# Startup of the layernorm and value phase: input loads moved to the sync queue, input weights staged in fp32 and cast on two engines, shorter Newton step, regrouped value matmuls

A Trainium2 kernel in raw Bass for eight cores, reviewed for correctness before it was run.

## The reference

~~~python
import numpy as np
import jax
import jax.numpy as jnp
def _softmax(x, axis=-1):
    return jax.nn.softmax(x, axis=axis)
def _gelu(x):
    return jax.nn.gelu(x, approximate=True)
def _silu(x):
    return jax.nn.silu(x)
def _sigmoid(x):
    return jax.nn.sigmoid(x)
def _layernorm(x, axis=-1, eps=1e-5):
    m = jnp.mean(x, axis=axis, keepdims=True)
    v = jnp.var(x, axis=axis, keepdims=True)
    return (x - m) / jnp.sqrt(v + eps)
def _scatter_add(tgt, idx, src, axis=0):
    return tgt.at[idx].add(src)
def _segment_sum(src, seg, n):
    return jax.ops.segment_sum(src, seg, n)
kernel_name = 'mk_prb_d1_jaxref_1024_ac2e21'
def setup_inputs(seed: int = 0):
    np.random.seed(seed)
    _w = jnp.asarray
    def _L0_attn_setup():
        import math
        import jax, jax.numpy as jnp
        import numpy as np
        NUM_HEADS = 8
        ATTN_STD = np.array([1.0, 2.0, 4.0, 8.0, 1.0, 2.0, 4.0, 8.0], dtype=np.float32)
        ATTN_OFFSET = np.array([-1.0, -2.0, -4.0, -8.0, -1.0, -2.0, -4.0, -8.0], dtype=np.float32)
        def _gaussian_attn_weights(qlen, dtype):
            stds = jnp.asarray(ATTN_STD, dtype=dtype)[:, None, None]
            offs = jnp.asarray(ATTN_OFFSET, dtype=dtype)[:, None, None]
            q = jnp.arange(qlen, dtype=dtype)[None, :, None]
            k = jnp.arange(qlen, dtype=dtype)[None, None, :]
            dist = k - q - offs
            inv_norm = 1.0 / (stds * math.sqrt(2.0 * math.pi))
            return inv_norm * jnp.exp(-0.5 * (dist / stds) ** 2)
        key = jax.random.key(seed)
        k1, k2, k3 = jax.random.split(key, 3)
        B, L, D = (2, 2048, 1024)
        values = jax.random.normal(k1, (B, L, D), dtype=jnp.float32)
        input_weights = 0.02 * jax.random.normal(k2, (D, D), dtype=jnp.float32)
        output_weight = 0.02 * jax.random.normal(k3, (D, D), dtype=jnp.float32)
        return {'values': values, 'input_weights': input_weights, 'output_weight': output_weight}
    _L0_attn_in = _L0_attn_setup()
    def _L0_ffn_setup():
        import jax, jax.numpy as jnp
        import numpy as np
        B, S, D = (4, 2048, 1024)
        N_EXPERTS, EXPERT_SIZE = (16, 256)
        WIDTH = N_EXPERTS * EXPERT_SIZE
        key = jax.random.key(seed)
        k_x, k_w1, k_w2, k_g = jax.random.split(key, 4)
        x = jax.random.normal(k_x, (B, S, D), dtype=jnp.float32)
        w1 = jax.random.normal(k_w1, (D, WIDTH), dtype=jnp.float32) / np.sqrt(D).astype(np.float32)
        b1 = jnp.zeros((WIDTH,), dtype=jnp.float32)
        w2 = jax.random.normal(k_w2, (WIDTH, D), dtype=jnp.float32) / np.sqrt(WIDTH).astype(np.float32)
        b2 = jnp.zeros((D,), dtype=jnp.float32)
        return {'x': x, 'w1': w1, 'b1': b1, 'w2': w2, 'b2': b2}
    _L0_ffn_in = _L0_ffn_setup()
    _d = {
        "L0_attn_values": _L0_attn_in["values"],
        "L0_attn_input_weights": _L0_attn_in["input_weights"],
        "L0_attn_output_weight": _L0_attn_in["output_weight"],
        "L0_ffn_w1": _L0_ffn_in["w1"],
        "L0_ffn_b1": _L0_ffn_in["b1"],
        "L0_ffn_w2": _L0_ffn_in["w2"],
        "L0_ffn_b2": _L0_ffn_in["b2"],
    }
    _x0 = _d["L0_attn_values"]
    _d["L0_attn_values"] = jax.random.normal(jax.random.fold_in(jax.random.key(seed), 1), (4, 4096, 1024), dtype=_x0.dtype)
    del _x0
    return _d
def reference(L0_attn_values, L0_attn_input_weights, L0_attn_output_weight, L0_ffn_w1, L0_ffn_b1, L0_ffn_w2, L0_ffn_b2):
    def _L0_attn_ref(values, input_weights, output_weight):
        import math
        import jax, jax.numpy as jnp
        import numpy as np
        NUM_HEADS = 8
        ATTN_STD = np.array([1.0, 2.0, 4.0, 8.0, 1.0, 2.0, 4.0, 8.0], dtype=np.float32)
        ATTN_OFFSET = np.array([-1.0, -2.0, -4.0, -8.0, -1.0, -2.0, -4.0, -8.0], dtype=np.float32)
        def _gaussian_attn_weights(qlen, dtype):
            stds = jnp.asarray(ATTN_STD, dtype=dtype)[:, None, None]
            offs = jnp.asarray(ATTN_OFFSET, dtype=dtype)[:, None, None]
            q = jnp.arange(qlen, dtype=dtype)[None, :, None]
            k = jnp.arange(qlen, dtype=dtype)[None, None, :]
            dist = k - q - offs
            inv_norm = 1.0 / (stds * math.sqrt(2.0 * math.pi))
            return inv_norm * jnp.exp(-0.5 * (dist / stds) ** 2)
        B, L, D = values.shape
        H = NUM_HEADS
        pd = D // H
        v = values @ input_weights.T
        v = v.reshape(B, L, H, pd).transpose(0, 2, 1, 3)
        probs = _gaussian_attn_weights(L, values.dtype)
        attended = jnp.einsum('hqk,bhkd->bhqd', probs, v)
        attended = attended.transpose(0, 2, 1, 3).reshape(B, L, D)
        return attended @ output_weight.T
    def _L0_ffn_ref(x, w1, b1, w2, b2):
        import jax, jax.numpy as jnp
        import numpy as np
        B, S, D = (4, 2048, 1024)
        N_EXPERTS, EXPERT_SIZE = (16, 256)
        WIDTH = N_EXPERTS * EXPERT_SIZE
        h = jax.nn.relu(jnp.einsum('bsd,dw->bsw', x, w1) + b1)
        return jnp.einsum('bsw,wd->bsd', h, w2) + b2
    x = L0_attn_values
    xn = _layernorm(x, axis=-1)
    x = x + _L0_attn_ref(xn, L0_attn_input_weights, L0_attn_output_weight) + _L0_ffn_ref(xn, L0_ffn_w1, L0_ffn_b1, L0_ffn_w2, L0_ffn_b2)
    return x
~~~

## The kernel before

This version passed the check below.

~~~python
import math
import numpy as np
import concourse.bass as bass
import concourse.mybir as mybir
from concourse.bass_utils import run_bass_kernel_spmd
F32 = mybir.dt.float32
BF16 = mybir.dt.bfloat16
AF = mybir.ActivationFunctionType
ALU = mybir.AluOpType
B, S, D, WID, NH = 4, 4096, 1024, 4096, 8
EPS = 1e-5
OWN = 2048
NT = 17
TOK = NT * 128
NO = 16
STD = [1.0, 2.0, 4.0, 8.0]
OFF = [-1.0, -2.0, -4.0, -8.0]
REACH = [16, 30, 62, 124]
PCOL = [128 + 2 * r for r in REACH]
POFF = [sum(PCOL[:k]) for k in range(4)]
GW = PCOL[3]
BASE = 16512
ACC_AT = 0
XN_AT = ACC_AT + 16 * 4096
WIN_AT = XN_AT + 8 * TOK * 2
V_AT = WIN_AT + 16384
ATT_AT = V_AT + NT * 2048
WOUT_AT = ATT_AT + 32768
MISC_AT = WOUT_AT + 16384
NPIECE = 4
PW = WID // NPIECE
PB = PW // 128
VORDER = [(0, 0, 256), (1, 0, 256), (0, 256, 256), (1, 256, 256), (2, 0, 256), (2, 256, 256),
          (0, 512, 256), (1, 512, 256), (2, 512, 256), (3, 0, 256), (3, 256, 256), (3, 512, 256),
          (0, 768, 256), (1, 768, 256), (2, 768, 256), (3, 768, 256)]
XT = 9
NP = 5
NSLOT = 6
VORDER += [(t, gq * 512, 512) for t in range(4, NT) for gq in range(2)]
NF2 = 32 * NPIECE + 1
def out_group(g2):
    if g2 >= NF2 - 2:
        return NO - 1, 512 + 256 * (g2 - (NF2 - 2)), 256
    o, gq = divmod(g2 % 32, 2)
    return o, gq * 512, 512
ROOT_BEHIND = {16: 7, 17: 8, 19: 9, 20: 10, 21: 11, 22: 12, 23: 13, 25: 14, 26: 15, 27: 16}
def groups_of(t):
    return max(i for i, g in enumerate(VORDER) if g[0] <= t) + 1
def build_nc():
    nc = bass.Bass("TRN2", target_bir_lowering=False)
    xp = nc.dram_tensor("xp", [TOK, D], F32, kind="ExternalInput").ap()
    w1 = nc.dram_tensor("w1", [D, WID], F32, kind="ExternalInput").ap()
    w2 = nc.dram_tensor("w2", [WID, D], F32, kind="ExternalInput").ap()
    wint = nc.dram_tensor("wint", [4, 2, 128, 1024], F32, kind="ExternalInput").ap()
    woutt = nc.dram_tensor("woutt", [D, D], F32, kind="ExternalInput").ap()
    small = nc.dram_tensor("small", [128, 36], F32, kind="ExternalInput").ap()
    b2t = nc.dram_tensor("b2t", [128, D], F32, kind="ExternalInput").ap()
    out = nc.dram_tensor("out", [OWN, D], F32, kind="ExternalOutput").ap()
    def at(name, cols, dt, off):
        return nc.alloc_sbuf_tensor_at(name, [128, cols], dt, offset=BASE + off).ap()
    acc = [at(f"acc{i}", 1024, F32, ACC_AT + i * 4096) for i in range(NO)]
    xn = at("xn", 8 * TOK, BF16, XN_AT)
    win_sb = at("win_sb", 8192, BF16, WIN_AT)
    vt = at("vt", NT * 1024, BF16, V_AT)
    att = at("att", 8 * OWN, BF16, ATT_AT)
    wout_sb = at("wout_sb", 8192, BF16, WOUT_AT)
    xntm = [at(f"xntm{i}", 1024, BF16, ATT_AT + (0, 2048, 4096, 6144, 28672, 30720)[i]) for i in range(NSLOT)]
    g0 = at("g0", GW, F32, ATT_AT + 8192)
    psq = [at(f"psq{k}", PCOL[k], F32, ATT_AT + 12288 + k * 1536) for k in range(4)]
    xh = at("xh", 1024, F32, ATT_AT + 24576)
    w1p = [at(f"w1p{i}", 8 * PW, BF16, (WIN_AT, V_AT + 16384)[i]) for i in range(2)]
    w2p = [at(f"w2p{i}", PB * 1024, BF16, (V_AT, ATT_AT + 16384)[i]) for i in range(2)]
    hid = [at(f"hid{i}", PB * 512, BF16, ATT_AT + i * 8192) for i in range(2)]
    b2_sb = at("b2_sb", 1024, F32, MISC_AT)
    prob = at("prob", sum(PCOL), BF16, MISC_AT + 4096)
    id_sb = at("id_sb", 128, BF16, MISC_AT + 6144)
    small_sb = at("small_sb", 36, F32, MISC_AT + 6400)
    one_sb = at("one_sb", 1, F32, MISC_AT + 7680)
    eps_sb = at("eps_sb", 1, F32, MISC_AT + 7744)
    lninv = at("lninv", 4, F32, MISC_AT + 7776)
    pre_sb = at("pre_sb", 1, F32, MISC_AT + 7712)
    st6 = [at(f"st6{i}", 12, F32, MISC_AT + 6592 + i * 64) for i in range(2)]
    mv = at("mv", 2 * NT, F32, MISC_AT + 6720)
    ve = at("ve", NT, F32, MISC_AT + 6880)
    rs = at("rs", NT, F32, MISC_AT + 6976)
    nw = at("nw", NT, F32, MISC_AT + 7072)
    i0 = at("i0", 128, F32, MISC_AT + 7168)
    def xin(t):
        return acc[t] if t < NO else xh
    pb = [nc.alloc_psum_tensor(f"pb{i}", [128, 512], F32).ap() for i in range(8)]
    ptr = [pb[6 + i].bitcast(BF16) for i in range(2)]
    sem = nc.alloc_semaphore
    s_x = [sem(f"s_x{i}") for i in range(NT)]
    s_i0, s_id, s_one, s_small, s_b2 = sem("s_i0"), sem("s_id"), sem("s_one"), sem("s_small"), sem("s_b2")
    s_win = [sem(f"s_win{i}") for i in range(4)]
    s_wout = sem("s_wout")
    s_w1 = [sem(f"s_w1{i}") for i in range(2)]
    s_w2 = [sem(f"s_w2{i}") for i in range(2)]
    s_iota, s_prob, s_step = sem("s_iota"), sem("s_prob"), sem("s_step")
    s_var, s_r0, s_root, s_xn = sem("s_var"), sem("s_r0"), sem("s_root"), sem("s_xn")
    s_xt, s_xfm = sem("s_xt"), sem("s_xfm")
    s_xd = [sem(f"s_xd{t}") for t in range(XT, NT)]
    s_vmm, s_vev = sem("s_vmm"), sem("s_vev")
    s_amm, s_ata, s_atd = sem("s_amm"), sem("s_ata"), sem("s_atd")
    s_omm, s_xb, s_y = sem("s_omm"), sem("s_xb"), sem("s_y")
    s_f1, s_relu, s_f2, s_fin = sem("s_f1"), sem("s_relu"), sem("s_f2"), sem("s_fin")
    s_o = sem("s_o")
    with nc.Block() as block:
        @block.sync
        def _(sync):
            sync.dma_start(xin(0)[:, :], xp[0:128, :]).then_inc(s_x[0], 16)
            sync.wait_ge(s_x[6], 16)
            sync.dma_start(small_sb[:, :], small[:, :]).then_inc(s_small, 16)
            sync.wait_ge(s_x[NT - 1], 16)
            for t in range(XT, NT):
                sync.wait_ge(s_xn, t + 1)
                sync.dma_start_transpose(
                    xn.rearrange("p (c n) -> p c n", c=8)[:, :, t * 128:(t + 1) * 128],
                    xntm[t % NSLOT][:, :]).then_inc(s_xd[t - XT], 16)
            sync.wait_ge(s_wout, 16)
            sync.dma_start(b2_sb[:, :], b2t[:, :]).then_inc(s_b2, 16)
            for g2 in range(32 * (NPIECE - 1), NF2):
                o, col, n = out_group(g2)
                sync.wait_ge(s_fin, g2 + 1)
                sync.dma_start(out[o * 128:(o + 1) * 128, col:col + n],
                               acc[o][:, col:col + n]).then_inc(s_o, 16)
            sync.wait_ge(s_o, 16 * (NF2 - 32 * (NPIECE - 1)))
            sync.nop()
        @block.gpsimd
        def _(g):
            def load_x(t):
                g.dma_start(xin(t)[:, :], xp[t * 128:(t + 1) * 128, :]).then_inc(s_x[t], 16)
            def load_win(q):
                g.dma_start(win_sb.rearrange("p (q h n) -> p q h n", q=4, h=2)[:, q, :, :],
                            wint[q].rearrange("h p n -> p h n")).then_inc(s_win[q], 16)
            load_x(1)
            load_win(0)
            g.iota(i0[:, :], pattern=[[-1, 128]], base=0, channel_multiplier=1,
                   allow_small_or_imprecise_dtypes=True).then_inc(s_i0, 1)
            load_x(2)
            load_win(1)
            load_x(3)
            load_win(2)
            load_x(4)
            load_win(3)
            for t in range(5, NT):
                load_x(t)
            g.iota(g0[:, :], pattern=[[-1, GW]], base=REACH[3], channel_multiplier=1,
                   allow_small_or_imprecise_dtypes=True).then_inc(s_iota, 1)
            def root(t):
                r, q, ve1 = rs[:, t:t + 1], nw[:, t:t + 1], ve[:, t:t + 1]
                g.wait_ge(s_r0, t + 1)
                done = 4 * (t - NP)
                g.tensor_scalar(ve1, mv[:, 2 * t + 1:2 * t + 2], float(np.float32(EPS)), None,
                                op0=ALU.add).then_inc(s_step, 1)
                g.tensor_tensor(q, r, r, op=ALU.mult).then_inc(s_step, 1)
                g.wait_ge(s_step, done + 2)
                g.tensor_tensor(q, q, ve1, op=ALU.mult).then_inc(s_step, 1)
                g.wait_ge(s_step, done + 3)
                g.tensor_scalar(q, q, -0.5, 1.5, op0=ALU.mult, op1=ALU.add).then_inc(s_step, 1)
                g.wait_ge(s_step, done + 4)
                g.tensor_tensor(r, r, q, op=ALU.mult).then_inc(s_root, 1)
            for t in range(NP, NT):
                root(t)
            g.wait_ge(s_xd[NT - 1 - XT], 16)
            g.dma_start(wout_sb.rearrange("p (c n) -> p c n", c=8),
                        woutt.rearrange("(c p) n -> p c n", p=128)).then_inc(s_wout, 16)
            def load_w1(p):
                g.dma_start(
                    w1p[p % 2].rearrange("p (c n) -> p c n", c=8),
                    w1.rearrange("(c p) n -> p c n", p=128)[:, :, p * PW:(p + 1) * PW]
                ).then_inc(s_w1[p % 2], 16)
            def load_w2(p):
                g.dma_start(
                    w2p[p % 2].rearrange("p (c n) -> p c n", c=PB),
                    w2.rearrange("(c p) n -> p c n", p=128)[:, p * PB:(p + 1) * PB, :]
                ).then_inc(s_w2[p % 2], 16)
            g.wait_ge(s_amm, 24)
            load_w1(0)
            g.wait_ge(s_amm, 32)
            load_w2(0)
            g.wait_ge(s_b2, 16)
            for o in range(NO):
                g.wait_ge(s_y, 2 * (o + 1))
                g.tensor_tensor(acc[o][:, :], acc[o][:, :], b2_sb[:, :], op=ALU.add).then_inc(s_xb, 1)
            g.wait_ge(s_omm, 32)
            load_w1(1)
            load_w2(1)
            for p in range(2, NPIECE):
                g.wait_ge(s_f1, 4 * PB * (p - 1))
                load_w1(p)
                g.wait_ge(s_f2, 32 * (p - 1))
                load_w2(p)
        @block.tensor
        def _(pe):
            def transposes(t):
                pe.wait_ge(s_xn, t + 1)
                if t >= 2:
                    pe.wait_ge(s_xfm, t - 1)
                for dc in range(8):
                    mm = pe.transpose(ptr[t % 2][:, dc * 128:(dc + 1) * 128],
                                      xntm[t % NSLOT][:, dc * 128:(dc + 1) * 128], id_sb[:, :])
                mm.then_inc(s_xt, 1)
            def values(i):
                t, col, n = VORDER[i]
                q, nq = col // 256, n // 256
                if t < XT:
                    pe.wait_ge(s_xfm, t + 1)
                else:
                    pe.wait_ge(s_xd[t - XT], 16)
                if t == 0:
                    pe.wait_ge(s_win[q], 16)
                if i >= 4:
                    pe.wait_ge(s_vev, i - 3)
                for dc in range(8):
                    mm = pe.matmul(
                        pb[i % 4][:, 0:n],
                        xn[:, dc * TOK + t * 128:dc * TOK + (t + 1) * 128],
                        win_sb.rearrange("p (q c n) -> p q c n", q=4, c=8)[:, q:q + nq, dc, :],
                        start=(dc == 0), stop=(dc == 7))
                mm.then_inc(s_vmm, 1)
            def attend(c):
                pe.wait_ge(s_vev, groups_of(4 * c + 4))
                if c == 0:
                    pe.wait_ge(s_prob, 4)
                for h in range(NH):
                    a = 8 * c + h
                    k, r = h % 4, REACH[h % 4]
                    if a >= 4:
                        pe.wait_ge(s_ata if a % 2 == 0 else s_atd, a // 2 - 1)
                    tiles = [t for t in range(4 * c - 1, 4 * c + 5) if t >= 0]
                    for t in tiles:
                        left = 128 * t - r
                        lo, hi = max(512 * c, left), min(512 * c + 512, left + PCOL[k])
                        mm = pe.matmul(
                            pb[4 + a % 4][:, lo - 512 * c:hi - 512 * c],
                            vt[:, t * 1024 + h * 128:t * 1024 + (h + 1) * 128],
                            prob[:, POFF[k] + lo - left:POFF[k] + hi - left],
                            start=(t == tiles[0]), stop=(t == tiles[-1]), skip_group_check=True)
                    mm.then_inc(s_amm, 1)
            def project(c):
                pe.wait_ge(s_ata, 4 * (c + 1))
                pe.wait_ge(s_atd, 4 * (c + 1))
                if c == 0:
                    pe.wait_ge(s_wout, 16)
                    pe.wait_ge(s_vev, len(VORDER))
                for og in range(8 * c, 8 * c + 8):
                    o, gq = divmod(og, 2)
                    if og >= 4:
                        pe.wait_ge(s_y, og - 3)
                    for h in range(NH):
                        mm = pe.matmul(
                            pb[og % 4][:, :],
                            att[:, h * OWN + o * 128:h * OWN + (o + 1) * 128],
                            wout_sb[:, h * 1024 + gq * 512:h * 1024 + (gq + 1) * 512],
                            start=(h == 0), stop=(h == 7))
                    mm.then_inc(s_omm, 1)
            def widen(p, c):
                for b in range(PB):
                    g1 = (4 * p + c) * PB + b
                    if g1 == 0:
                        pe.wait_ge(s_ata, 16)
                        pe.wait_ge(s_atd, 16)
                    if g1 >= 4:
                        pe.wait_ge(s_relu, g1 - 3)
                    if c == 0 and b == 0:
                        pe.wait_ge(s_w1[p % 2], 16 * (p // 2 + 1))
                    for dc in range(8):
                        col = dc * PW + b * 128
                        mm = pe.matmul(
                            pb[4 + g1 % 4][:, :], w1p[p % 2][:, col:col + 128],
                            xn[:, dc * TOK + c * 512:dc * TOK + (c + 1) * 512],
                            start=(dc == 0), stop=(dc == 7))
                    mm.then_inc(s_f1, 1)
            def narrow(p, c):
                i = 4 * p + c
                pe.wait_ge(s_relu, PB * (i + 1))
                if c == 0:
                    pe.wait_ge(s_w2[p % 2], 16 * (p // 2 + 1))
                for g2 in range(8 * i, NF2 if i == 4 * NPIECE - 1 else 8 * i + 8):
                    o, col, n = out_group(g2)
                    tt = o % 4
                    if g2 == 0:
                        pe.wait_ge(s_y, 32)
                    if g2 >= 4:
                        pe.wait_ge(s_fin, g2 - 3)
                    for b in range(PB):
                        mm = pe.matmul(
                            pb[g2 % 4][:, 0:n],
                            hid[i % 2][:, b * 512 + tt * 128:b * 512 + (tt + 1) * 128],
                            w2p[p % 2][:, b * 1024 + col:b * 1024 + col + n],
                            start=(b == 0), stop=(b == PB - 1))
                    mm.then_inc(s_f2, 1)
            def warm(n):
                for _ in range(n):
                    pe.matmul(pb[5][:, 0:128], id_sb[:, :], id_sb[:, :], start=True, stop=True)
            pe.wait_ge(s_id, 1)
            warm(44)
            transposes(0)
            warm(36)
            values(0)
            transposes(1)
            warm(14)
            values(1)
            warm(14)
            values(2)
            transposes(2)
            for i in range(3, 7):
                values(i)
            transposes(3)
            for i in range(7, 12):
                values(i)
            transposes(4)
            for i in range(12, 16):
                values(i)
            for t in range(4, NT):
                values(2 * t + 8)
                if t + 1 < XT:
                    transposes(t + 1)
                values(2 * t + 9)
            attend(0)
            attend(1)
            attend(2)
            project(0)
            attend(3)
            project(1)
            project(2)
            project(3)
            widen(0, 0)
            for i in range(4 * NPIECE):
                if i + 1 < 4 * NPIECE:
                    widen(*divmod(i + 1, 4))
                narrow(*divmod(i, 4))
        @block.vector
        def _(v):
            def stats(t):
                v.wait_ge(s_x[t], 16)
                v.bn_stats(st6[t % 2][:, 0:6], xin(t)[:, 0:512])
                v.bn_stats(st6[t % 2][:, 6:12], xin(t)[:, 512:1024])
                v.drain()
                if t >= NP:
                    v.bn_aggr(mv[:, 2 * t:2 * t + 2], st6[t % 2][:, :]).then_inc(s_var, 1)
                    return
                v.bn_aggr(mv[:, 2 * t:2 * t + 2], st6[t % 2][:, :])
                v.drain()
                v.tensor_scalar(ve[:, t:t + 1], mv[:, 2 * t + 1:2 * t + 2], float(np.float32(EPS)),
                                None, op0=ALU.add).then_inc(s_var, 1)
            def normalise(t):
                r, q = rs[:, t:t + 1], nw[:, t:t + 1]
                if t >= NP:
                    v.wait_ge(s_root, t - NP + 1)
                else:
                    v.wait_ge(s_r0, t + 1)
                    v.scalar_tensor_tensor(q, r, ve[:, t:t + 1], r, op0=ALU.mult, op1=ALU.mult)
                    v.drain()
                    v.tensor_scalar(q, q, -0.5, 1.5, op0=ALU.mult, op1=ALU.add)
                    v.drain()
                    v.tensor_mul(r, r, q)
                    v.drain()
                if NSLOT <= t < XT + NSLOT:
                    v.wait_ge(s_xt, t - NSLOT + 1)
                elif t >= XT + NSLOT:
                    v.wait_ge(s_xd[t - NSLOT - XT], 16)
                v.tensor_scalar(xntm[t % NSLOT][:, :], xin(t)[:, :], mv[:, 2 * t:2 * t + 1], r,
                                op0=ALU.subtract, op1=ALU.mult).then_inc(s_xn, 1)
            def att_odd(c):
                for a in range(8 * c + 1, 8 * c + 8, 2):
                    v.wait_ge(s_amm, a + 1)
                    col = (a % 8) * OWN + c * 512
                    v.tensor_copy(att[:, col:col + 512], pb[4 + a % 4][:, :]).then_inc(s_atd, 1)
            def residual(c):
                for og in range(8 * c, 8 * c + 8):
                    o, gq = divmod(og, 2)
                    dst = acc[o][:, gq * 512:(gq + 1) * 512]
                    v.wait_ge(s_omm, og + 1)
                    v.tensor_tensor(dst, pb[og % 4][:, :], dst, op=ALU.add).then_inc(s_y, 1)
            v.memset(eps_sb[:, :], float(np.float32(EPS)))
            for k in range(4):
                v.memset(lninv[:, k:k + 1], -math.log(STD[k] * math.sqrt(2.0 * math.pi)))
            v.memset(one_sb[:, :], 1.0).then_inc(s_one, 1)
            v.wait_ge(s_i0, 1)
            v.tensor_scalar(id_sb[:, :], i0[:, :], 0.0, None, op0=ALU.is_equal).then_inc(s_id, 1)
            for t in range(5):
                stats(t)
                normalise(t)
            stats(5)
            for t in range(5, NT):
                if t + 1 < NT:
                    stats(t + 1)
                normalise(t)
            att_odd(0)
            att_odd(1)
            att_odd(2)
            residual(0)
            att_odd(3)
            residual(1)
            residual(2)
            residual(3)
            for g2 in range(NF2):
                o, col, n = out_group(g2)
                dst = acc[o][:, col:col + n]
                if g2 < 32 and col == 0:
                    v.wait_ge(s_xb, o + 1)
                v.wait_ge(s_f2, g2 + 1)
                v.tensor_tensor(dst, pb[g2 % 4][:, 0:n], dst, op=ALU.add).then_inc(s_fin, 1)
        @block.scalar
        def _(sc):
            def rstd(t):
                r = rs[:, t:t + 1]
                sc.wait_ge(s_var, t + 1)
                if t >= NP:
                    sc.activation(r, mv[:, 2 * t + 1:2 * t + 2], AF.Ln, bias=eps_sb[:, 0:1])
                else:
                    sc.activation(r, ve[:, t:t + 1], AF.Ln)
                sc.drain()
                sc.activation(r, r, AF.Exp, scale=-0.5).then_inc(s_r0, 1)
            def xn_out(t):
                sc.wait_ge(s_xt, t + 1)
                sc.copy(xn.rearrange("p (c n) -> p c n", c=8)[:, :, t * 128:(t + 1) * 128],
                        ptr[t % 2][:, :].rearrange("p (c n) -> p c n", c=8)).then_inc(s_xfm, 1)
            def value_out(i):
                t, col, n = VORDER[i]
                sc.wait_ge(s_vmm, i + 1)
                sc.copy(vt[:, t * 1024 + col:t * 1024 + col + n], pb[i % 4][:, 0:n]).then_inc(s_vev, 1)
            def kernel_row(k):
                lo = REACH[3] - REACH[k]
                if k == 0:
                    sc.wait_ge(s_iota, 1)
                    sc.wait_ge(s_small, 16)
                sc.activation(psq[k][:, :], g0[:, lo:lo + PCOL[k]], AF.Square,
                              bias=one_sb[:, 0:1], scale=small_sb[:, 32 + k:33 + k])
                sc.drain()
                sc.activation(prob[:, POFF[k]:POFF[k] + PCOL[k]], psq[k][:, :], AF.Exp,
                              bias=lninv[:, k:k + 1], scale=-0.5).then_inc(s_prob, 1)
            def att_even(c):
                for a in range(8 * c, 8 * c + 8, 2):
                    sc.wait_ge(s_amm, a + 1)
                    col = (a % 8) * OWN + c * 512
                    sc.copy(att[:, col:col + 512], pb[4 + a % 4][:, :]).then_inc(s_ata, 1)
            sc.wait_ge(s_one, 1)
            sc.activation(pre_sb[:, :], one_sb[:, :], AF.Ln)
            rstd(0)
            xn_out(0)
            rstd(1)
            value_out(0)
            xn_out(1)
            rstd(2)
            value_out(1)
            value_out(2)
            xn_out(2)
            value_out(3)
            rstd(3)
            for i in range(4, 7):
                value_out(i)
            xn_out(3)
            value_out(7)
            rstd(4)
            for i in range(8, 12):
                value_out(i)
            xn_out(4)
            rstd(5)
            value_out(12)
            value_out(13)
            rstd(6)
            value_out(14)
            value_out(15)
            for t in range(4, NT):
                value_out(2 * t + 8)
                if t + 1 < XT:
                    xn_out(t + 1)
                if 2 * t + 8 in ROOT_BEHIND:
                    rstd(ROOT_BEHIND[2 * t + 8])
                value_out(2 * t + 9)
                if 2 * t + 9 in ROOT_BEHIND:
                    rstd(ROOT_BEHIND[2 * t + 9])
                if 10 <= t < 14:
                    kernel_row(t - 10)
            for c in range(4):
                att_even(c)
            sc.wait_ge(s_small, 16)
            for g1 in range(4 * NPIECE * PB):
                i, b = divmod(g1, PB)
                blk = (i // 4) * PB + b
                sc.wait_ge(s_f1, g1 + 1)
                sc.activation(hid[i % 2][:, b * 512:(b + 1) * 512], pb[4 + g1 % 4][:, :], AF.Relu,
                              bias=small_sb[:, blk:blk + 1]).then_inc(s_relu, 1)
    return nc
_NC_CACHE = None
def kernel(L0_attn_values, L0_attn_input_weights, L0_attn_output_weight,
           L0_ffn_w1, L0_ffn_b1, L0_ffn_w2, L0_ffn_b2):
    global _NC_CACHE
    x = np.asarray(L0_attn_values, dtype=np.float32)
    wint = np.asarray(L0_attn_input_weights, dtype=np.float32).T.reshape(2, 4, 128, 4, 256)
    wint = np.ascontiguousarray(wint.transpose(3, 0, 2, 1, 4)).reshape(4, 2, 128, 1024)
    woutt = np.ascontiguousarray(np.asarray(L0_attn_output_weight, dtype=np.float32).T)
    w1 = np.ascontiguousarray(np.asarray(L0_ffn_w1, dtype=np.float32))
    w2 = np.ascontiguousarray(np.asarray(L0_ffn_w2, dtype=np.float32))
    b1 = np.asarray(L0_ffn_b1, dtype=np.float32)
    b2 = np.asarray(L0_ffn_b2, dtype=np.float32)
    b2t = np.ascontiguousarray(np.broadcast_to(b2[None, :], (128, D)))
    if _NC_CACHE is None:
        _NC_CACHE = build_nc()
    nc = _NC_CACHE
    in_maps = []
    for c in range(8):
        b = c // 2
        if c % 2 == 0:
            xp = np.ascontiguousarray(x[b, :TOK])
            sgn = 1.0
        else:
            xp = np.ascontiguousarray(x[b, S - TOK:][::-1])
            sgn = -1.0
        small = np.empty((128, 36), dtype=np.float32)
        small[:, :32] = b1.reshape(32, 128).T
        small[:, 32:] = [sgn / std for std in STD]
        in_maps.append(dict(xp=xp, w1=w1, w2=w2, wint=wint, woutt=woutt,
                            small=small, b2t=b2t))
    res = run_bass_kernel_spmd(nc, in_maps, core_ids=list(range(8)))
    outp = np.empty((B, S, D), dtype=np.float32)
    for c in range(8):
        b = c // 2
        o = res.results[c]["out"]
        if c % 2 == 0:
            outp[b, :OWN] = o
        else:
            outp[b, OWN:] = o[::-1]
    return outp
~~~

## The change

The change aims to shorten the start of the kernel. All x tiles and the input weights are loaded from the sync engine as plain fp32 copies. The weights land in staging buffers that borrow space not yet in use, and the scalar and vector engines each cast one half to bf16. The Newton refinement of the inverse standard deviation drops to three tensor_scalar instructions, and six 256-column value groups are merged into three of 512, so that the tensor engine gets going sooner with less evacuation work.

~~~diff
--- before.py
+++ after.py
@@ -29,11 +29,12 @@
 MISC_AT = WOUT_AT + 16384
 NPIECE = 4
 PW = WID // NPIECE
 PB = PW // 128
-VORDER = [(0, 0, 256), (1, 0, 256), (0, 256, 256), (1, 256, 256), (2, 0, 256), (2, 256, 256),
-          (0, 512, 256), (1, 512, 256), (2, 512, 256), (3, 0, 256), (3, 256, 256), (3, 512, 256),
-          (0, 768, 256), (1, 768, 256), (2, 768, 256), (3, 768, 256)]
+VORDER = [(0, 0, 256), (1, 0, 256), (0, 256, 256), (1, 256, 256), (2, 0, 512),
+          (0, 512, 256), (1, 512, 256), (2, 512, 256), (3, 0, 512),
+          (0, 768, 256), (1, 768, 256), (2, 768, 256), (3, 512, 512)]
+NV4 = len(VORDER)
 XT = 9
 NP = 5
 NSLOT = 6
 VORDER += [(t, gq * 512, 512) for t in range(4, NT) for gq in range(2)]
@@ -42,9 +43,9 @@
     if g2 >= NF2 - 2:
         return NO - 1, 512 + 256 * (g2 - (NF2 - 2)), 256
     o, gq = divmod(g2 % 32, 2)
     return o, gq * 512, 512
-ROOT_BEHIND = {16: 7, 17: 8, 19: 9, 20: 10, 21: 11, 22: 12, 23: 13, 25: 14, 26: 15, 27: 16}
+ROOT_BEHIND = {13: 7, 14: 8, 16: 9, 17: 10, 18: 11, 19: 12, 20: 13, 22: 14, 23: 15, 24: 16}
 def groups_of(t):
     return max(i for i, g in enumerate(VORDER) if g[0] <= t) + 1
 def build_nc():
     nc = bass.Bass("TRN2", target_bir_lowering=False)
@@ -67,8 +68,9 @@
     xntm = [at(f"xntm{i}", 1024, BF16, ATT_AT + (0, 2048, 4096, 6144, 28672, 30720)[i]) for i in range(NSLOT)]
     g0 = at("g0", GW, F32, ATT_AT + 8192)
     psq = [at(f"psq{k}", PCOL[k], F32, ATT_AT + 12288 + k * 1536) for k in range(4)]
     xh = at("xh", 1024, F32, ATT_AT + 24576)
+    wst = [at(f"wst{q}", 2048, F32, (WOUT_AT, WOUT_AT + 8192, V_AT + 18432, V_AT + 26624)[q]) for q in range(4)]
     w1p = [at(f"w1p{i}", 8 * PW, BF16, (WIN_AT, V_AT + 16384)[i]) for i in range(2)]
     w2p = [at(f"w2p{i}", PB * 1024, BF16, (V_AT, ATT_AT + 16384)[i]) for i in range(2)]
     hid = [at(f"hid{i}", PB * 512, BF16, ATT_AT + i * 8192) for i in range(2)]
     b2_sb = at("b2_sb", 1024, F32, MISC_AT)
@@ -92,8 +94,9 @@
     sem = nc.alloc_semaphore
     s_x = [sem(f"s_x{i}") for i in range(NT)]
     s_i0, s_id, s_one, s_small, s_b2 = sem("s_i0"), sem("s_id"), sem("s_one"), sem("s_small"), sem("s_b2")
     s_win = [sem(f"s_win{i}") for i in range(4)]
+    s_wa, s_wd = sem("s_wa"), sem("s_wd")
     s_wout = sem("s_wout")
     s_w1 = [sem(f"s_w1{i}") for i in range(2)]
     s_w2 = [sem(f"s_w2{i}") for i in range(2)]
     s_iota, s_prob, s_step = sem("s_iota"), sem("s_prob"), sem("s_step")
@@ -107,10 +110,24 @@
     s_o = sem("s_o")
     with nc.Block() as block:
         @block.sync
         def _(sync):
-            sync.dma_start(xin(0)[:, :], xp[0:128, :]).then_inc(s_x[0], 16)
-            sync.wait_ge(s_x[6], 16)
+            def load_x(t):
+                sync.dma_start(xin(t)[:, :], xp[t * 128:(t + 1) * 128, :]).then_inc(s_x[t], 16)
+            def load_win(q):
+                sync.dma_start(wst[q].rearrange("p (h n) -> p h n", h=2),
+                               wint[q].rearrange("h p n -> p h n")).then_inc(s_win[q], 16)
+            load_x(0)
+            load_x(1)
+            load_win(0)
+            load_x(2)
+            load_win(1)
+            load_x(3)
+            load_win(2)
+            load_x(4)
+            load_win(3)
+            for t in range(5, NT):
+                load_x(t)
             sync.dma_start(small_sb[:, :], small[:, :]).then_inc(s_small, 16)
             sync.wait_ge(s_x[NT - 1], 16)
             for t in range(XT, NT):
                 sync.wait_ge(s_xn, t + 1)
@@ -127,40 +144,22 @@
             sync.wait_ge(s_o, 16 * (NF2 - 32 * (NPIECE - 1)))
             sync.nop()
         @block.gpsimd
         def _(g):
-            def load_x(t):
-                g.dma_start(xin(t)[:, :], xp[t * 128:(t + 1) * 128, :]).then_inc(s_x[t], 16)
-            def load_win(q):
-                g.dma_start(win_sb.rearrange("p (q h n) -> p q h n", q=4, h=2)[:, q, :, :],
-                            wint[q].rearrange("h p n -> p h n")).then_inc(s_win[q], 16)
-            load_x(1)
-            load_win(0)
             g.iota(i0[:, :], pattern=[[-1, 128]], base=0, channel_multiplier=1,
                    allow_small_or_imprecise_dtypes=True).then_inc(s_i0, 1)
-            load_x(2)
-            load_win(1)
-            load_x(3)
-            load_win(2)
-            load_x(4)
-            load_win(3)
-            for t in range(5, NT):
-                load_x(t)
             g.iota(g0[:, :], pattern=[[-1, GW]], base=REACH[3], channel_multiplier=1,
                    allow_small_or_imprecise_dtypes=True).then_inc(s_iota, 1)
             def root(t):
                 r, q, ve1 = rs[:, t:t + 1], nw[:, t:t + 1], ve[:, t:t + 1]
+                done = 2 * (t - NP)
                 g.wait_ge(s_r0, t + 1)
-                done = 4 * (t - NP)
-                g.tensor_scalar(ve1, mv[:, 2 * t + 1:2 * t + 2], float(np.float32(EPS)), None,
-                                op0=ALU.add).then_inc(s_step, 1)
-                g.tensor_tensor(q, r, r, op=ALU.mult).then_inc(s_step, 1)
+                g.tensor_scalar(ve1, mv[:, 2 * t + 1:2 * t + 2], float(np.float32(EPS)), -0.5,
+                                op0=ALU.add, op1=ALU.mult).then_inc(s_step, 1)
+                g.wait_ge(s_step, done + 1)
+                g.tensor_scalar(q, ve1, r, r, op0=ALU.mult, op1=ALU.mult).then_inc(s_step, 1)
                 g.wait_ge(s_step, done + 2)
-                g.tensor_tensor(q, q, ve1, op=ALU.mult).then_inc(s_step, 1)
-                g.wait_ge(s_step, done + 3)
-                g.tensor_scalar(q, q, -0.5, 1.5, op0=ALU.mult, op1=ALU.add).then_inc(s_step, 1)
-                g.wait_ge(s_step, done + 4)
-                g.tensor_tensor(r, r, q, op=ALU.mult).then_inc(s_root, 1)
+                g.tensor_scalar(r, q, 1.5, r, op0=ALU.add, op1=ALU.mult).then_inc(s_root, 1)
             for t in range(NP, NT):
                 root(t)
             g.wait_ge(s_xd[NT - 1 - XT], 16)
             g.dma_start(wout_sb.rearrange("p (c n) -> p c n", c=8),
@@ -208,9 +207,10 @@
                     pe.wait_ge(s_xfm, t + 1)
                 else:
                     pe.wait_ge(s_xd[t - XT], 16)
                 if t == 0:
-                    pe.wait_ge(s_win[q], 16)
+                    pe.wait_ge(s_wa, q + 1)
+                    pe.wait_ge(s_wd, q + 1)
                 if i >= 4:
                     pe.wait_ge(s_vev, i - 3)
                 for dc in range(8):
                     mm = pe.matmul(
@@ -294,31 +294,29 @@
             def warm(n):
                 for _ in range(n):
                     pe.matmul(pb[5][:, 0:128], id_sb[:, :], id_sb[:, :], start=True, stop=True)
             pe.wait_ge(s_id, 1)
-            warm(44)
+            warm(56)
             transposes(0)
-            warm(36)
+            warm(24)
+            transposes(1)
             values(0)
-            transposes(1)
-            warm(14)
+            warm(8)
             values(1)
-            warm(14)
-            values(2)
             transposes(2)
-            for i in range(3, 7):
+            for i in range(2, 5):
                 values(i)
             transposes(3)
-            for i in range(7, 12):
+            for i in range(5, 9):
                 values(i)
             transposes(4)
-            for i in range(12, 16):
+            for i in range(9, NV4):
                 values(i)
             for t in range(4, NT):
-                values(2 * t + 8)
+                values(NV4 + 2 * (t - 4))
                 if t + 1 < XT:
                     transposes(t + 1)
-                values(2 * t + 9)
+                values(NV4 + 2 * (t - 4) + 1)
             attend(0)
             attend(1)
             attend(2)
             project(0)
@@ -337,33 +335,33 @@
                 v.wait_ge(s_x[t], 16)
                 v.bn_stats(st6[t % 2][:, 0:6], xin(t)[:, 0:512])
                 v.bn_stats(st6[t % 2][:, 6:12], xin(t)[:, 512:1024])
                 v.drain()
-                if t >= NP:
-                    v.bn_aggr(mv[:, 2 * t:2 * t + 2], st6[t % 2][:, :]).then_inc(s_var, 1)
-                    return
-                v.bn_aggr(mv[:, 2 * t:2 * t + 2], st6[t % 2][:, :])
-                v.drain()
-                v.tensor_scalar(ve[:, t:t + 1], mv[:, 2 * t + 1:2 * t + 2], float(np.float32(EPS)),
-                                None, op0=ALU.add).then_inc(s_var, 1)
+                v.bn_aggr(mv[:, 2 * t:2 * t + 2], st6[t % 2][:, :]).then_inc(s_var, 1)
             def normalise(t):
                 r, q = rs[:, t:t + 1], nw[:, t:t + 1]
                 if t >= NP:
                     v.wait_ge(s_root, t - NP + 1)
                 else:
+                    v.drain()
+                    v.tensor_scalar(ve[:, t:t + 1], mv[:, 2 * t + 1:2 * t + 2], float(np.float32(EPS)), -0.5,
+                                    op0=ALU.add, op1=ALU.mult)
+                    v.drain()
                     v.wait_ge(s_r0, t + 1)
-                    v.scalar_tensor_tensor(q, r, ve[:, t:t + 1], r, op0=ALU.mult, op1=ALU.mult)
+                    v.tensor_scalar(q, ve[:, t:t + 1], r, r, op0=ALU.mult, op1=ALU.mult)
                     v.drain()
-                    v.tensor_scalar(q, q, -0.5, 1.5, op0=ALU.mult, op1=ALU.add)
-                    v.drain()
-                    v.tensor_mul(r, r, q)
+                    v.tensor_scalar(r, q, 1.5, r, op0=ALU.add, op1=ALU.mult)
                     v.drain()
                 if NSLOT <= t < XT + NSLOT:
                     v.wait_ge(s_xt, t - NSLOT + 1)
                 elif t >= XT + NSLOT:
                     v.wait_ge(s_xd[t - NSLOT - XT], 16)
                 v.tensor_scalar(xntm[t % NSLOT][:, :], xin(t)[:, :], mv[:, 2 * t:2 * t + 1], r,
                                 op0=ALU.subtract, op1=ALU.mult).then_inc(s_xn, 1)
+            def cast_win(q):
+                v.wait_ge(s_win[q], 16)
+                v.tensor_copy(win_sb.rearrange("p (q h n) -> p q h n", q=4, h=2)[:, q, 1, :],
+                              wst[q][:, 1024:2048]).then_inc(s_wd, 1)
             def att_odd(c):
                 for a in range(8 * c + 1, 8 * c + 8, 2):
                     v.wait_ge(s_amm, a + 1)
                     col = (a % 8) * OWN + c * 512
@@ -379,11 +377,17 @@
                 v.memset(lninv[:, k:k + 1], -math.log(STD[k] * math.sqrt(2.0 * math.pi)))
             v.memset(one_sb[:, :], 1.0).then_inc(s_one, 1)
             v.wait_ge(s_i0, 1)
             v.tensor_scalar(id_sb[:, :], i0[:, :], 0.0, None, op0=ALU.is_equal).then_inc(s_id, 1)
-            for t in range(5):
+            stats(0)
+            stats(1)
+            normalise(0)
+            cast_win(0)
+            normalise(1)
+            for t in range(2, 5):
                 stats(t)
                 normalise(t)
+                cast_win(t - 1)
             stats(5)
             for t in range(5, NT):
                 if t + 1 < NT:
                     stats(t + 1)
@@ -407,18 +411,19 @@
         def _(sc):
             def rstd(t):
                 r = rs[:, t:t + 1]
                 sc.wait_ge(s_var, t + 1)
-                if t >= NP:
-                    sc.activation(r, mv[:, 2 * t + 1:2 * t + 2], AF.Ln, bias=eps_sb[:, 0:1])
-                else:
-                    sc.activation(r, ve[:, t:t + 1], AF.Ln)
+                sc.activation(r, mv[:, 2 * t + 1:2 * t + 2], AF.Ln, bias=eps_sb[:, 0:1])
                 sc.drain()
                 sc.activation(r, r, AF.Exp, scale=-0.5).then_inc(s_r0, 1)
             def xn_out(t):
                 sc.wait_ge(s_xt, t + 1)
                 sc.copy(xn.rearrange("p (c n) -> p c n", c=8)[:, :, t * 128:(t + 1) * 128],
                         ptr[t % 2][:, :].rearrange("p (c n) -> p c n", c=8)).then_inc(s_xfm, 1)
+            def cast_win(q):
+                sc.wait_ge(s_win[q], 16)
+                sc.copy(win_sb.rearrange("p (q h n) -> p q h n", q=4, h=2)[:, q, 0, :],
+                        wst[q][:, 0:1024]).then_inc(s_wa, 1)
             def value_out(i):
                 t, col, n = VORDER[i]
                 sc.wait_ge(s_vmm, i + 1)
                 sc.copy(vt[:, t * 1024 + col:t * 1024 + col + n], pb[i % 4][:, 0:n]).then_inc(s_vev, 1)
@@ -439,41 +444,46 @@
                     sc.copy(att[:, col:col + 512], pb[4 + a % 4][:, :]).then_inc(s_ata, 1)
             sc.wait_ge(s_one, 1)
             sc.activation(pre_sb[:, :], one_sb[:, :], AF.Ln)
             rstd(0)
+            rstd(1)
+            cast_win(0)
             xn_out(0)
-            rstd(1)
-            value_out(0)
             xn_out(1)
             rstd(2)
+            value_out(0)
             value_out(1)
+            cast_win(1)
+            xn_out(2)
             value_out(2)
-            xn_out(2)
+            rstd(3)
             value_out(3)
-            rstd(3)
-            for i in range(4, 7):
-                value_out(i)
+            cast_win(2)
+            value_out(4)
             xn_out(3)
+            value_out(5)
+            rstd(4)
+            value_out(6)
+            cast_win(3)
             value_out(7)
-            rstd(4)
-            for i in range(8, 12):
-                value_out(i)
+            value_out(8)
             xn_out(4)
             rstd(5)
+            value_out(9)
+            value_out(10)
+            rstd(6)
+            value_out(11)
             value_out(12)
-            value_out(13)
-            rstd(6)
-            value_out(14)
-            value_out(15)
             for t in range(4, NT):
-                value_out(2 * t + 8)
+                i = NV4 + 2 * (t - 4)
+                value_out(i)
                 if t + 1 < XT:
                     xn_out(t + 1)
-                if 2 * t + 8 in ROOT_BEHIND:
-                    rstd(ROOT_BEHIND[2 * t + 8])
-                value_out(2 * t + 9)
-                if 2 * t + 9 in ROOT_BEHIND:
-                    rstd(ROOT_BEHIND[2 * t + 9])
+                if i in ROOT_BEHIND:
+                    rstd(ROOT_BEHIND[i])
+                value_out(i + 1)
+                if i + 1 in ROOT_BEHIND:
+                    rstd(ROOT_BEHIND[i + 1])
                 if 10 <= t < 14:
                     kernel_row(t - 10)
             for c in range(4):
                 att_even(c)
~~~

## The check

The check is the build for the chip, then a run in the instruction-level simulator with its race detector on. The run must end, and the outputs must be finite and agree with the reference within bounds. The ways it can end:

A. it passes
B. a data race: two accesses to the same memory (SBUF, PSUM or DRAM) that nothing orders, a PSUM bank conflict among them
C. a semaphore race: a wait that different increments can meet, or an increment or clear that is not ordered with a wait and can change what the wait sees
D. deadlock or hang: instructions wait on each other for ever, whether the build finds the cycle, the simulator stops, or the run times out
E. NaN or inf turns up in an output or on the way
F. wrong values: finite, but they differ from the reference by more than the check allows
G. a read of memory that was never written or still holds another tile's data, or an access out of bounds
H. the build refuses the kernel: no space, an operand or instruction that the hardware rules do not allow, or a check of the builder such as low-precision accumulation
I. the chip stops the program with an error

## The review, before the run

**Staging buffers (most reused memory).** Each `wst[q]` is 8192 bytes.
- `wst[0]` and `wst[1]` fill WOUT exactly. `wst[2]` covers vt tiles 9–12 and `wst[3]` covers tiles 13–16, ending at 26624 + 8192 = 34816 = NT*2048.
- The first `value_out` into tile 9 is i = 13 + 2*5 = 23. It waits on `s_vmm`, and the PE has by then passed `pe.wait_ge(s_wa, q + 1)` and `pe.wait_ge(s_wd, q + 1)` with q = 3 at values(9). Both halves have therefore been read before tile 9 is written.
- The wout DMA overwrites `wst[0]` and `wst[1]`. GpSimd first runs root(16), which waits for `s_r0` ≥ 17. That increment comes from ACT after its casts and a drain. Its `s_var` chain and `s_xd[7]` place it after the DVE casts too.
- `load_w1(0)` over win_sb still follows `s_amm` ≥ 24, which comes after all value matmuls.

**Cast layout.** The DMA is fp32 to fp32, so the sync queue may carry it. The Trainium skill's DMA page reserves casting for GpSimd, and the cast has left the DMA. Columns 0:1024 of `wst[q]` are h = 0 (ACT) and 1024:2048 are h = 1 (DVE). They go to `[:, q, 0, :]` and `[:, q, 1, :]`, the same places the old DMA filled.

**VORDER.** There are 13 groups before tile 4. Tiles 0 and 1 have four 256 groups. Tile 2 has 512+256+256 and tile 3 has 512+512, so every column is covered once. The 512 groups come after the tile-0 waits for their q's: (2,0,512) at i = 4 follows q = 1 at i = 2, and (3,512,512) at i = 12 follows q = 3 at i = 9. A 512-column fp32 output is exactly one bank. The rotation `s_vev >= i - 3` is unchanged, and `len(VORDER)` is 39 after the change.

**Deadlock, traced in order.**
- DVE runs stats(0), stats(1), normalise(0), cast 0, normalise(1). ACT's rstd(0) and rstd(1) need only `s_var` 1 and 2, both produced before any wait on `s_r0`.
- rstd(2) needs stats(2), which follows normalise(1), whose `s_r0` ≥ 2 is already met.
- value_out(2) needs both second casts. ACT's is earlier in its own stream, and DVE's follows normalise(2), fed by rstd(2).
- value_out(5) needs cast 2, which on DVE follows normalise(3), fed by rstd(3). value_out(9) needs cast 3, which follows normalise(4), fed by rstd(4). Each rstd precedes its use on ACT.
- ROOT_BEHIND is the old map shifted by 3 and still covers 7–16 once each. rstd(9) at 16 needs stats(9), after normalise(7), fed by rstd(7) at 13. rstd(16) at 24 needs stats(16), after normalise(14), fed by rstd(14) at 22 and `s_xt` ≥ 9 from transposes(8). All are met.

**Newton step.** ve = -0.5(var+eps), q = ve·r·r, r = (q+1.5)·r, which equals the old formula. On GpSimd `done = 2 * (t - NP)` matches two `s_step` increments per trip, with a wait before each dependent read. On DVE a drain separates each dependent pair, and the leading `v.drain()` covers bn_aggr into `mv`. The in-place `r` as both scalar and output is read at load.

**Other reads.** `eps_sb` is now read from rstd(0). Its memset precedes both `s_one` and `s_var` in DVE order. ve has no ACT reader any more. st6 alternates, with drains between reuses.

**Queues.** Each x load and each input-weight load has its own semaphore used once. Removing the `s_x[6]` wait only brings the `small` load forward. The DMA transposes remain one stream on SP.

**Least trusted.** The least trusted place is `g.tensor_scalar(r, q, 1.5, r, ...)`: pointer scalars on GpSimd, with an immediate mixed with a pointer. The skill's page on DVE scalar operands speaks of an immediate beside another scalar of its own dtype. That supports the mix on the Vector engine, but no page spells it out for GpSimd. All operands are fp32 [128,1] starting at partition 0, so no rule shown forbids it.

Chances: A 92%, B 2.5%, C 0.5%, D 1%, E 0.5%, F 1%, G 0.5%, H 1.5%, I 0.5%.

Forecast: A.

## The result

The version passed the check. It also gave the right result on a Trainium2 chip.

## An earlier try

An earlier version of this change failed with a data race:

~~~text
RaceCondition: Single-core race (core 0)
READ(mv_96) without proper synchronization with prior op WRITE(mv_96) which is DVE instruction #25, but this READ is only synchronized with DVE instructions through #24.
Prior Instruction I-3797 : DVE BNStatsAggregate out=[dt.float32@mv_96_set+4:[[34, 128], [1, 2]]] in=[dt.float32@st60_94_set:[[12, 128], [1, 12]]]  update:S[s_var]++1
Current Instruction I-3798 : DVE TensorScalarPtr out=[dt.float32@ve_97_set+2:[[17, 128], [1, 1]]] in=[dt.float32@mv_96_set+5:[[34, 128], [1, 1]], 0.000009999999747378752, -0.5] op0=AluOpType.add reverse0=False op1=AluOpType.mult reverse1=False apply_transpose=False is_tensor_scalar_addr=False is_scalar_tensor_tensor=False is_tensor_tensor_scan=False negate_second_output=False 
~~~

From that version to this one:

~~~diff
--- before.py
+++ after.py
@@ -342,6 +342,7 @@
                 if t >= NP:
                     v.wait_ge(s_root, t - NP + 1)
                 else:
+                    v.drain()
                     v.tensor_scalar(ve[:, t:t + 1], mv[:, 2 * t + 1:2 * t + 2], float(np.float32(EPS)), -0.5,
                                     op0=ALU.add, op1=ALU.mult)
                     v.drain()
~~~

## Which parts matter

Each of these was run through the same check:

- the change without its part at lines 131 to 212 (from `def load_x(t):`) of the kernel before: failed with a data race ("RaceCondition: Single-core race (core 0) / WRITE(acc1_44) without proper synchronization with prior op WRITE(acc1_44) that updates s_x1 to 16, but this WRITE only waited on s_x1 >= 0. Both are SDMA packets (numbered per (queue, engine) ring, over the whole run, in the order their producers registered them): prior is packets on SWDGE queue 0 (qPoolDynamic) engines 0,1,2,3,4,5,6,7,8,9,10,11,12,13,14,15 (#0 on engine 0); current is packets on HWDGE queue of SP (qSPDynamicHW) engines 0,1,2,3,4,5,6,7,8,9,10,11,12,13,14,15 (#1 on engine 0): different DMA queue")
- the change without its part at lines 353 to 386 (from `v.wait_ge(s_r0, t + 1)`) of the kernel before: read memory that it had not written, or went out of bounds ("RuntimeError: Attempt to read data for sbuf tensor ve_97 (id: 60) accessed memory that's uninitialized")

## Why

The parts fit because what moved to a new engine or a new place is still ordered, by a line of its own or by a chain of waits that was already there.

**`mv` on the vector engine.** `stats` now ends at `v.bn_aggr(...)`, and the read of the variance moved to the head of `normalise`. In `for t in range(2, 5)`, `normalise(t)` comes directly after `stats(t)`, so only the leading `v.drain()` separates the write from the read. The wait `v.wait_ge(s_r0, t + 1)` comes too late, since the `ve` instruction stands before it.

The earlier try lacked that drain and failed as a data race. The tool named `mv_96_set+4` and `ve_97_set+2`, which is t = 2. Tiles 0 and 1 escaped: `stats(1)` holds a drain between `bn_aggr` of tile 0 and `normalise(0)`, and the drains in `normalise(0)` stand between `bn_aggr` of tile 1 and `normalise(1)`. The one added line is the whole difference from that failing version to this one.

**`ve` and who fills it.** The write left `stats`, so `normalise` must supply it for t < 5. The run without the part from `v.wait_ge(s_r0, t + 1)` stopped on an uninitialised read of `ve_97`. The scalar engine no longer reads `ve`: its `Ln` takes `mv` with `bias=eps_sb[:, 0:1]`, and that memset stands ahead of the increments of `s_one` and `s_var` in the vector stream.

**One owner for each load.** With the old GpSimd loads left in, the run failed on two unordered writes to `acc1`, one from `qPoolDynamic` and one from `qSPDynamicHW`. Each `s_x` and `s_win` semaphore now has one DMA behind it. The first report hides whatever else that part would have broken.

**Staging memory.** `wst[2]` begins at V_AT + 18432, which is value tile 9. Its first overwrite is group 13 + 2*5 = 23. The scalar engine waits there for `s_vmm` at 24, and the tensor engine issued `pe.wait_ge(s_wa, q + 1)` and `pe.wait_ge(s_wd, q + 1)` with q = 3 at group 9. Without one of the two counters, the tensor engine could have read half of a `win_sb` block, such as q = 1, before its cast (not run). `wst[0]` and `wst[1]` lie under `wout_sb`, whose load follows `root(16)` and `s_xd[7]`, both behind the casts.

**Counts.** `root` raises `s_step` twice a trip, and `done = 2 * (t - NP)` agrees. Had the old factor 4 stayed, t = 6 would wait for 5 with only 3 ever reached (not run). `ROOT_BEHIND` was shifted by 3 with the 13 early groups and still holds each of 7 to 16 once.

**Wait order across engines.** One chain to trace is `value_out(5)`, which needs group 5 and so the vector engine's `cast_win(2)`. That cast follows `normalise(3)`, which needs `rstd(3)`. On the scalar engine `rstd(3)` stands before `value_out(5)`, so this chain closes no cycle. `cast_win(3)` and `rstd(4)` stand in the same relation to `value_out(9)`.

**Numbers.** With ve = -0.5(var + eps), (ve·r·r + 1.5)·r is the old step in algebra. Scaling by -0.5 is exact, though the rounding order of the products on GpSimd changed. The check and the chip both accepted it.

**Not settled.** No run removed a cast wait, the `s_step` waits or the later drains alone. Their necessity is read from the code.

## On a chip

A simulator pass does not by itself show that silicon sees each small result in time or handles GpSimd `tensor_scalar` with pointer scalars alike; here the chip run also gave the right result. For the first point, the Trainium skill's page "VectorE: DVE Perf Modes" reports stale reads between consecutive dependent vector instructions without a semaphore, and its PSUM page says that a drain waits for the engine to go fully idle. For the GpSimd form nothing shown states the rule, only the code and that run.

## The review in hindsight

The forecast was right. The step that decided it was "On DVE a drain separates each dependent pair, and the leading `v.drain()` covers bn_aggr into `mv`": the earlier try without that drain failed exactly there. The trace of `rstd` against the casts and the check of value tile 9 against `wst[2]` also closed the deadlock and reuse questions with real indices.

One flaw is a matter of weight. The least trust went to the GpSimd pointer scalars, while the `mv` read got half a sentence. Asking which trips have nothing else between `bn_aggr` and the `ve` instruction would have picked out t = 2, 3 and 4 as resting on one line.

## What to carry to other kernels

When an instruction moves from one helper to another, look again at the drain or semaphore that stood before it, in every order in which the helpers are called. Interleaving can cover the first trips and leave a later one bare, as t = 2 was in the earlier try. When loads or a temporary change owner, check that the old writer is gone and that each remaining reader has a new one; the two runs with a part left out failed on just these.
